# A change to a kernel

A Trainium2 kernel in raw Bass. Each change is traced through the code before it is run; then its result is given, and at the end why.

## The inputs

From the reference program:

~~~python
kernel_name = 'mk_prb_d1_jaxref_r8_260678'
_drawn_inputs = setup_inputs
def setup_inputs(seed: int=0):
    np.random.seed(seed)
    _w = jnp.asarray
    def _L0_attn_setup():
        import jax, jax.numpy as jnp
        import numpy as np
        DIM = 128
        HEADS = 16
        DIM_HEAD = 64
        SOFTCLAMP = 50.0
        def _rmsnorm(x, w):
            eps = jnp.finfo(x.dtype).eps
            var = jnp.mean(jnp.square(x), axis=-1, keepdims=True)
            return x * jax.lax.rsqrt(var + eps) * w
        def _head_rmsnorm(x, gamma):
            norm = jnp.linalg.norm(x, axis=-1, keepdims=True)
            normed = x / jnp.maximum(norm, 1e-12)
            scale = (gamma + 1.0) * DIM_HEAD ** 0.5
            return normed * scale[None, :, None, :]
        key = jax.random.key(seed)
        ks = jax.random.split(key, 7)
        b, n = (4, 256)
        di = HEADS * DIM_HEAD
        s = 0.02
        return {'tokens': jax.random.normal(ks[0], (b, n, DIM), dtype=jnp.float32), 'norm_w': jnp.ones((DIM,), dtype=jnp.float32), 'Wq': jax.random.normal(ks[1], (DIM, di), dtype=jnp.float32) * s, 'Wkv': jax.random.normal(ks[2], (DIM, 2 * di), dtype=jnp.float32) * s, 'Wo': jax.random.normal(ks[3], (di, DIM), dtype=jnp.float32) * s, 'q_gamma': jnp.zeros((HEADS, DIM_HEAD), dtype=jnp.float32), 'k_gamma': jnp.zeros((HEADS, DIM_HEAD), dtype=jnp.float32)}
    _L0_attn_in = _L0_attn_setup()
    def _L0_ffn_setup():
        import jax, jax.numpy as jnp
        import numpy as np
        LORA_DIM = 16
        LORA_TOKEN_INDEX = 1
        B, S, D, H = (4, 256, 128, 512)
        key = jax.random.key(seed)
        ks = jax.random.split(key, 6)
        x = jax.random.normal(ks[0], (B, S, D), dtype=jnp.float32)
        W1 = jax.random.normal(ks[1], (H, D), dtype=jnp.float32) * 0.02
        b1 = jnp.zeros((H,), dtype=jnp.float32)
        W2 = jax.random.normal(ks[2], (D, H), dtype=jnp.float32) * 0.02
        b2 = jnp.zeros((D,), dtype=jnp.float32)
        scale = jnp.asarray(0.001, dtype=jnp.float32)
        return {'x': x, 'W1': W1, 'b1': b1, 'W2': W2, 'b2': b2, 'scale': scale}
    _L0_ffn_in = _L0_ffn_setup()
    _d = {'L0_attn_tokens': _L0_attn_in['tokens'], 'L0_attn_norm_w': _L0_attn_in['norm_w'], 'L0_attn_Wq': _L0_attn_in['Wq'], 'L0_attn_Wkv': _L0_attn_in['Wkv'], 'L0_attn_Wo': _L0_attn_in['Wo'], 'L0_attn_q_gamma': _L0_attn_in['q_gamma'], 'L0_attn_k_gamma': _L0_attn_in['k_gamma'], 'L0_ffn_W1': _L0_ffn_in['W1'], 'L0_ffn_b1': _L0_ffn_in['b1'], 'L0_ffn_W2': _L0_ffn_in['W2'], 'L0_ffn_b2': _L0_ffn_in['b2'], 'L0_ffn_scale': _L0_ffn_in['scale']}
    _x0 = _d['L0_attn_tokens']
    _d['L0_attn_tokens'] = jax.random.normal(jax.random.fold_in(jax.random.key(seed), 1), (32, 256, 128), dtype=_x0.dtype)
    del _x0
    return _d
def setup_inputs(seed=0):
    import zlib
    import numpy as np
    out = dict(_drawn_inputs(seed))
    spreads = {'L0_attn_norm_w': (1.0, 0.6),
     'L0_attn_q_gamma': (0.0, 0.8),
     'L0_attn_k_gamma': (0.0, 0.8),
     'L0_ffn_b1': (0.0, 0.322),
     'L0_ffn_b2': (0.0, 0.1)}
    factors = {'L0_attn_Wq': 3.341, 'L0_attn_Wkv': 2.957, 'L0_attn_Wo': 2.948}
    for name, (base, spread) in spreads.items():
        noise = np.random.default_rng([zlib.crc32(name.encode()), seed]).standard_normal(out[name].shape)
        drawn = base * np.exp(spread * noise) if base else spread * noise
        out[name] = jnp.asarray(drawn.astype(out[name].dtype))
    for name, factor in factors.items():
        out[name] = (out[name] * factor).astype(out[name].dtype)
    return out
~~~

## The kernel

This version passes the check below. Parts that the changes do not touch are left out, as marked.

~~~python
from contextlib import ExitStack
import concourse.bass as bass
from concourse import mybir
F32 = mybir.dt.float32
F32R = mybir.dt.float32r
BF16 = mybir.dt.bfloat16
F16 = mybir.dt.float16
I32 = mybir.dt.int32
ALU = mybir.AluOpType
ACT = mybir.ActivationFunctionType
AX_X = mybir.AxisListType.X
P = 128
HEADS = 16
DH = 64
PAIRS = HEADS // 2
HIDDEN = 512
HC = HIDDEN // P
RANK = 4
BLOCK = 32
ROWS = 2 * BLOCK + 2 * RANK
SOFTCLAMP = 50.0
LN_EPS = 1e-5
RMS_EPS = 2.0 ** -23
NORM2_MIN = 1e-24
RSQRT_SEED = float(0x5F3759DF - (1 << 22) - (1 << 30))
LIFT = 4.1588830833596715
AUX_BANKS = 3
AUX = [
    (0, "k", 2, 1), (0, "k", 3, 1), (0, "oT", 0, -1),
    (1, "xT", 0, 2), (1, "low", 0, 0), (1, "oT", 1, -1),
    (2, "oT", 2, -1), (2, "low", 1, 0), (2, "oT", 3, -1),
    (3, "hid", 0, 0), (3, "hid", 1, 0),
    (4, "q", 0, 2), (4, "q", 1, 2),
    (5, "v", 0, 1), (5, "v", 1, 1),
    (6, "k", 0, 2), (6, "k", 1, 2), (6, "v", 2, 1), (6, "v", 3, 1),
    (7, "q", 2, 2), (7, "q", 3, 2),
]
assert len(AUX) % AUX_BANKS == 0
PER_BATCH = {"xT": 1, "q": 4, "k": 4, "v": 4, "oT": 4, "low": 2, "hid": 2}
STAGE = {3: "load", 2: "turn", 1: "front", 0: "attn", -1: "back"}
SCORE_BANKS = 2
RING = 2
VALUES_LAG = 2
SCALAR_STEPS = [
    [("half",), ("tanh",), ("q", 3, 1), ("exp",), ("k", 2, 1), ("k", 3, 1)],
    [("half",), ("tanh",), ("oT", 0, -1), ("exp",), ("xT", 0, 2)],
    [("half",), ("tanh",), ("oT", 1, -1), ("exp",), ("oT", 2, -1)],
    [("half",), ("tanh",), ("oT", 3, -1), ("exp",), ("hid", 0, 0), ("hid", 1, 0)],
    [("half",), ("tanh",), ("exp",), ("q", 0, 2)],
    [("half",), ("tanh",), ("q", 1, 2), ("exp",), ("v", 0, 1)],
    [("half",), ("tanh",), ("v", 1, 1), ("exp",), ("k", 0, 2), ("k", 1, 2), ("v", 2, 1)],
    [("half",), ("tanh",), ("v", 3, 1), ("exp",), ("q", 2, 2)],
]
VECTOR_STEPS = [
    [("halves",), ("q", 2, 1), ("divide",), ("normalise",), ("q", 3, 1), ("result",), ("sum", 3, 1)],
    [("halves",), ("sum", 4, 1), ("divide",), ("normalise",), ("sum", 5, 1), ("xT", 0, 2), ("low", 0, 0)],
    [("halves",), ("sum", 6, 1), ("sum", 7, 1), ("divide",), ("normalise",), ("seed", 0), ("low", 1, 0), ("seed", 1)],
    [("halves",), ("divide",), ("newton", 0), ("normalise",), ("newton", 1), ("newton", 2), ("newton", 3), ("newton", 4)],
    [("halves",), ("divide",), ("newton", 5), ("newton", 6), ("newton", 7), ("newton", 8), ("normalise",), ("norm_stats",),
     ("q", 0, 2)],
    [("halves",), ("divide",), ("normalise",), ("q", 1, 2), ("sum", 0, 2), ("sum", 1, 2), ("v", 0, 1)],
    [("halves",), ("divide",), ("v", 1, 1), ("normalise",), ("v", 2, 1)],
    [("halves",), ("divide",), ("normalise",), ("v", 3, 1), ("sum", 2, 2)],
]
POOL_STEPS = [
    [("lo",)],
    [("square", 2, 1), ("square", 3, 1), ("lo",)],
    [("bias",), ("lo",)],
    [("select",), ("lo",)],
    [("lo",)],
    [("rstd",), ("lo",)],
    [("norm_apply",), ("lo",)],
    [("square", 0, 2), ("square", 1, 2), ("lo",)],
]
NORMALISE_LEAD = 4
SELECT_SLOT = 0
STORE_SLOT = 2
Y_PRODUCTS = {1: 4, 2: 4, 3: 3, 4: 4, 5: 4, 6: 1, 7: 4}
class Step:
    def __init__(self, half, odd, stages):
        self.half, self.odd, self.stages = half, odd, stages
        self.number = None if not isinstance(half, int) else 2 * half + odd
    def batch(self, ahead):
        m = self.odd + ahead
        return 2 * self.half + m, m % 2, self.half + m // 2
def stages_of(n, batches):
    out = set()
    if 0 <= n < batches:
        out.add("attn")
    if 0 <= n + 1 < batches:
        out.add("front")
    if 0 <= n + 2 < batches:
        out.add("turn")
        if n > -2:
            out.add("norm")
    if 0 <= n + 3 < batches:
        out.add("load")
    if 0 <= n - 1 < batches:
        out.add("back")
    if 0 <= n - 2 < batches:
        out.add("store")
    return out
def block_kernel(nc, tokens, norm_w, wq, wkv, wo, q_gamma, k_gamma, w1, b1, w2, b2, scale, out):
    batches, seq, dim = tokens.shape
    TT = seq // P
    assert dim == P and TT == 2 and wq.shape[1] == HEADS * DH and w1.shape[0] == HIDDEN and batches % 2 == 0
    QK = 2 * HEADS * DH
    QKV = QK + HEADS * DH
    with ExitStack() as ctx:
        def sb(name, shape, dt=F32):
            return ctx.enter_context(nc.sbuf_tensor(name, shape, dt))
        def sem(name):
            return ctx.enter_context(nc.semaphore(name))
        ps_scores = ctx.enter_context(nc.psum_tensor("ps_scores", [P, SCORE_BANKS, 512], F32))
        ps_o = ctx.enter_context(nc.psum_tensor("ps_o", [P, 512], F32))
        ps_aux = ctx.enter_context(nc.psum_tensor("ps_aux", [P, AUX_BANKS, 512], F32))
        ps_n = ctx.enter_context(nc.psum_tensor("ps_n", [P, 512], F32))
        ps_y = ctx.enter_context(nc.psum_tensor("ps_y", [P, 512], F32))
# ... lines 119 to 166 left out
        o_sb = sb("o_sb", [P, 2, TT, HEADS * DH])
        oT = sb("oT", [P, PAIRS, seq])
        sel_raw = sb("sel_raw", [ROWS, 2, P])
        sel_rows = sb("sel_rows", [ROWS, 2, P], F16)
# ... lines 171 to 173 left out
        w2_eff = sb("w2_eff", [P, 2, HC, P])
        hid = sb("hid", [P, 2, HC, seq])
        g_raw = hid[:].rearrange("p a c t -> p a (c t)")
        y_sb = sb("y_sb", [P, 2, TT, P])
        w_loaded = [sem(f"w_loaded{i}") for i in range(3)]
# ... lines 179 to 200 left out
        mid_made = sem("mid_made")
        q_squared = sem("q_squared")
        k_squared = sem("k_squared")
        norm2_made = sem("norm2_made")
        seed_made = sem("seed_made")
        newton_step = sem("newton_step")
        q_scaled = sem("q_scaled")
        qk_normed = sem("qk_normed")
        scores_done = sem("scores_done")
# ... lines 210 to 214 left out
        o_normed = sem("o_normed")
        aux_filled = {k: sem(f"{k}_filled") for k in PER_BATCH}
        xT_split = sem("xT_split")
        xnT_copied = sem("xnT_copied")
        k_copied = sem("k_copied")
        v_hi_made = sem("v_hi_made")
        v_split = sem("v_split")
        half_hi_made = sem("half_hi_made")
        half_lo_made = sem("half_lo_made")
        heads_turned = [sem(f"heads_turned{c}") for c in range(4)]
        oT_copied = sem("oT_copied")
        sel_copied = sem("sel_copied")
        low_made = sem("low_made")
        weff_made = sem("weff_made")
        gelu_done = sem("gelu_done")
        y_filled = sem("y_filled")
        xb2_made = sem("xb2_made")
        y_added = sem("y_added")
        AUX_READ = {"xT": (xT_split, 1), "q": (q_scaled, 1), "k": (k_copied, 1),
                    "v": (v_split, 1),
                    "oT": (oT_copied, 1), "low": (weff_made, 1), "hid": (gelu_done, 2)}
        def wait(eng, s, value):
            if isinstance(value, int) and value <= 0:
                return
            eng.wait_ge(s, value)
        def wait_bank(eng, st, index):
            for back in range(1, 3 * len(AUX)):
                i = index - back * AUX_BANKS
                rounds, j = i // len(AUX), i % len(AUX)
                if rounds < -1:
                    return
                _, kind, k, ahead = AUX[j]
                if STAGE[ahead] in (st.stages if rounds == 0 else st.before):
                    s, per = AUX_READ[kind]
                    wait(eng, s, per * PER_BATCH[kind] * st.batch(ahead + rounds)[0] + per * (k + 1))
                    return
        def aux_tasks(st, slot):
            for i, (s, kind, k, ahead) in enumerate(AUX):
                if s == slot and STAGE[ahead] in st.stages:
                    yield i, kind, k, ahead
        def bank_of(kind, k):
            i = [(what, n) for _, what, n, _ in AUX].index((kind, k))
            return ps_aux[:, i % AUX_BANKS, :]
        def pair_of(st, slot, lag):
            ahead, pair = (0, slot - lag) if slot >= lag else (-1, slot - lag + PAIRS)
            there = "attn" if ahead == 0 else "back"
            return (ahead, pair) if there in st.stages else None
        def pair_of_qk(par, pair):
            return qk[:, par].rearrange("p t (j n) -> p (t j) n", j=2)[:, :, pair * P:(pair + 1) * P]
        def ahead_of(st, slot, lead):
            ahead, pair = (slot + lead) // PAIRS, (slot + lead) % PAIRS
            return (ahead, pair) if STAGE[ahead] in st.stages else None
        def run_all(eng, run):
            for n in range(-2, batches + 2):
                st = Step(n // 2, n % 2, stages_of(n, batches))
                st.before = stages_of(n - 1, batches)
                run(st)
        block = ctx.enter_context(nc.Block())
        @block.sync
        def _(sp):
            def x_of(b):
                return tokens[bass.ds(b, 1)].rearrange("o (t p) d -> p (o t) d", p=P)
            sp.dma_start(x_in[:, 0], tokens[0].rearrange("(t p) d -> p t d", p=P)).then_inc(x_loaded[0], 16)
            sp.dma_start(nw_col[:], norm_w.rearrange("(p o) -> p o", o=1)).then_inc(w_loaded[0], 16)
# ... lines 279 to 284 left out
            sp.dma_start(b1_raw[:], b1.rearrange("(c p) -> c p", p=P)).then_inc(ffn_loaded, 16)
            for j, gamma in enumerate((q_gamma, k_gamma)):
                sp.dma_start(g_raw[:, j], gamma.rearrange("(o h) d -> o (h d)", o=1).to_broadcast([P, HEADS * DH]))\
                    .then_inc(gammas_loaded, 16)
# ... lines 289 to 291 left out
            def load_rows(st):
                b, par, _ = st.batch(1)
                normed, used = [v if isinstance(v, int) else sp.to_reg(v) for v in (b + 1, 3 * b)]
                sp.wait_ge(xn_made, normed)
                if isinstance(b, int) and b == 0:
                    sp.wait_ge(rows_cleared, 1)
                wait(sp, sel_copied, used)
                for j in range(2):
                    for at in range(0, ROWS, BLOCK):
                        sp.dma_start(sel_raw[at:at + 2 * RANK, j], xn[1 + j:4 * RANK + j:2, par, 0])\
                            .then_inc(rows_loaded, 16)
            def turn_heads(st, ahead, pair):
                b, _, _ = st.batch(ahead)
                wait(sp, scores_done, 2 * PAIRS * (b - 1) + 2 * pair + 2)
                for half, made in enumerate((half_hi_made, half_lo_made)):
                    sp.wait_ge(made, PAIRS * b + pair + 1)
                    sp.dma_start(heads_T[:, half, pair].rearrange("p t j n -> p (t j) n"),
                                 halves16[:, pair % 4, half].rearrange("p a n -> p (a n)"),
                                 transpose=True).then_inc(heads_turned[pair % 4], 16)
            def run(st):
                if "load" in st.stages:
                    b, par, _ = st.batch(3)
                    if not (isinstance(b, int) and b < 2):
                        wait(sp, xn_made, b - 1)
                        sp.dma_start(x_in[:, par], x_of(b)).then_inc(x_loaded[par], 16)
                if "attn" in st.stages:
                    b, par, _ = st.batch(0)
                    wait(sp, xb2_made, b - 1)
                    sp.dma_start(x_res[:, par], x_of(b)).then_inc(res_loaded[par], 16)
                for s in range(PAIRS):
                    if "front" in st.stages and s == SELECT_SLOT:
                        load_rows(st)
                    turned = ahead_of(st, s, NORMALISE_LEAD - 1)
                    if turned:
                        turn_heads(st, *turned)
                    if "store" in st.stages and s == STORE_SLOT:
                        b, par, _ = st.batch(-2)
                        wait(sp, y_added, b + 1)
                        sp.dma_start(out[bass.ds(b, 1)].rearrange("o (t p) d -> p (o t) d", p=P),
                                     y_sb[:, par]).then_inc(y_stored[par], 16)
# ... lines 332 to 335 left out
        def _(pe):
            def mm3(o, hi_l, lo_l, hi_r, lo_r, last=True):
                pe.matmul(o, hi_l, hi_r, start=True, stop=False)
                pe.matmul(o, hi_l, lo_r, start=False, stop=False)
                return pe.matmul(o, lo_l, hi_r, start=False, stop=last)
# ... lines 341 to 346 left out
            pe.transpose(ps_o[:, 0:HC], b1_raw[:], ident[0:HC, 0:HC]).then_inc(ffn_turned, 1)
            def aux(st, i, kind, k, ahead):
                wait_bank(pe, st, i)
                bank = ps_aux[:, i % AUX_BANKS, :]
                b, par, _ = st.batch(ahead)
                done = aux_filled[kind]
                if kind == "xT":
                    wait(pe, xn_made, b + 1)
                    for t in range(TT):
                        pe.transpose(bank[:, t * P:(t + 1) * P], xh[:, t], ident[:])
                    for t in range(TT):
                        ins = pe.transpose(bank[:, seq + t * P:seq + (t + 1) * P], xn[:, par, t], ident[:])
                elif kind in ("q", "k"):
                    t, c = k // 2, k % 2 + (0 if kind == "q" else 2)
                    if kind == "q" and k == 0:
                        if isinstance(b, int) and b == 0:
                            pe.wait_ge(w_split, 3)
                        wait(pe, xT_split, b + 1)
                    tok, col = slice(t * P, (t + 1) * P), slice(c * 512, (c + 1) * 512)
                    ins = mm3(bank, xhT_hi[:, par, tok], xhT_lo[:, par, tok], w_hi[:, col], w_lo[:, col])
                elif kind == "v":
                    t, c = k // 2, k % 2
                    tok, col = slice(t * P, (t + 1) * P), slice(QK + c * 512, QK + (c + 1) * 512)
                    ins = mm3(bank, xhT_hi[:, par, tok], xhT_lo[:, par, tok], w_hi[:, col], w_lo[:, col])
                elif kind == "oT":
                    wait(pe, o_normed, PAIRS * b + 2 * k + 2)
                    for j in range(2):
                        for t in range(TT):
                            at = (2 * k + j) * P
                            ins = pe.transpose(bank[:, (j * TT + t) * P:(j * TT + t + 1) * P],
                                               o_sb[:, par, t, at:at + P], ident[:])
                elif kind == "low":
                    wait(pe, low_made, 2 * b + k + 1)
                    rows = low1[:].rearrange("p a b -> p (a b)") if k == 0 else low2[:].rearrange("p a b c -> p (a b c)")
                    ins = pe.matmul(bank, sel_rows[:, 1, :], rows, start=True, stop=True)
                elif kind == "hid":
                    if k == 0:
                        wait(pe, weff_made, 2 * b + 1)
                    for j in range(2):
                        ins = pe.matmul(bank[:, j * seq:(j + 1) * seq], w1_eff[:, 2 * k + j], xnT[:, b % 3],
                                        start=True, stop=True)
                ins.then_inc(done, 1)
            def scores(st, pair):
                b, par, _ = st.batch(0)
                wait(pe, heads_turned[pair % 4], 32 * ((PAIRS * b + pair) // 4 + 1))
                wait(pe, clamp_done, PAIRS * b + pair)
                hi, lo, q, k = 0, 1, 0, 1
                for t in range(TT):
                    for i, (left, right) in enumerate(((hi, hi), (lo, hi), (hi, lo))):
                        for odd in range(2):
                            rows = slice(DH * odd, DH * odd + DH)
                            ins = pe.matmul(ps_scores[:, odd, t * seq:(t + 1) * seq],
                                            heads_T[rows, left, pair, t, k], heads_T[rows, right, pair, :, q],
                                            start=(i == 0), stop=(i == 2))
                            if t == TT - 1 and i == 2:
                                ins.then_inc(scores_done, 1)
            def values(st, s, ahead, pair):
                b, par, _ = st.batch(ahead)
                if pair == 0:
                    wait(pe, v_split, 4 * b + 4)
                wait(pe, lo_made, PAIRS * b + pair + 1)
                wait(pe, o_normed, PAIRS * b + pair)
                n = st.batch(0)[0]
                wait(pe, qk_normed, min(PAIRS * n + s - 1 + NORMALISE_LEAD + 1, PAIRS * batches))
                if s == 3:
                    wait(pe, seed_made, min(2 * (n + 2), 2 * batches))
                if s in (4, 5):
                    wait(pe, newton_step, min(9 * (n + 2) - (4 if s == 4 else 0), 9 * batches))
                buf = pair % RING
                for j in range(2):
                    h = 2 * pair + j
                    hi = probs[:, buf, j].bitcast(BF16)[:, 1::2]
                    for t in range(TT):
                        at = (t * 2 + j) * (DH + 1)
                        full = ps_o[:, at:at + DH + 1]
                        for u in range(TT):
                            col = slice(u * seq + t * P, u * seq + (t + 1) * P)
                            pe.matmul(full, hi[:, col], v_hi[:, par, u, h], start=(u == 0), stop=False)
                            pe.matmul(full[:, 0:DH], hi[:, col], v_lo[:, par, u, h], start=False, stop=False)
                            ins = pe.matmul(full, probs_lo[:, buf, j, col], v_hi[:, par, u, h],
                                            start=False, stop=(u == TT - 1))
                ins.then_inc(attended, 1)
            def result(st, first, count):
                b, par, _ = st.batch(-1)
                n = HC + PAIRS
                for j in range(first, first + count):
                    t, i = j // n, j % n
                    tok, pair = slice(t * P, (t + 1) * P), i - HC
                    o = ps_y[:, tok]
                    if j == 0:
                        wait(pe, gelu_done, 4 * b + 4)
                        wait(pe, y_added, b)
                    if t == 0 and pair >= 0 and pair % 2 == 0:
                        wait(pe, oT_copied, 4 * b + pair // 2 + 1)
                    if pair < 0:
                        ins = pe.matmul(o, hid[:, par, i, tok], w2_eff[:, par, i], start=(i == 0), stop=False)
                    else:
                        ins = pe.matmul(o, oT[:, pair, tok], wo_sb[:, pair], start=False, stop=(i == n - 1))
                if first + count == TT * n:
                    ins.then_inc(y_filled, 1)
            def run(st):
                if st.number == 0:
                    pe.wait_ge(consts_loaded, 16 * 3)
                for s in range(PAIRS):
                    if "attn" in st.stages:
                        scores(st, s)
                    late = pair_of(st, s, VALUES_LAG)
                    if late:
                        values(st, s, *late)
                    for task in aux_tasks(st, s):
                        aux(st, *task)
                    if "back" in st.stages and s in Y_PRODUCTS:
                        result(st, sum(Y_PRODUCTS.get(i, 0) for i in range(s)), Y_PRODUCTS[s])
            run_all(pe, run)
        @block.scalar
        def _(act):
            def tanh(st, pair):
                b, _, _ = st.batch(0)
                wait(act, scores_done, 2 * PAIRS * b + 2 * pair + 2)
                wait(act, probs_done, PAIRS * b + pair)
                nc.scalar.activation(clamped[:].rearrange("p j n -> p (j n)"),
                                     ps_scores[:].rearrange("p j n -> p (j n)"), ACT.Tanh).then_inc(clamp_done, 1)
            def exp(st, pair):
                b, _, _ = st.batch(0)
                wait(act, clamp_done, PAIRS * b + pair + 1)
                wait(act, attended, PAIRS * b + pair + 1 - RING)
                nc.scalar.activation(probs[:, pair % RING].rearrange("p j n -> p (j n)"),
                                     clamped[:].rearrange("p j n -> p (j n)"), ACT.Exp, bias=LIFT,
                                     scale=SOFTCLAMP * DH ** -0.5).then_inc(probs_done, 1)
            def half(st, ahead, pair):
                b, _, _ = st.batch(ahead)
                act.wait_ge(qk_normed, PAIRS * b + pair + 1)
                wait(act, heads_turned[pair % 4], 32 * ((PAIRS * b + pair) // 4))
                nc.scalar.copy(halves16[:, pair % 4, 0].rearrange("p a n -> p (a n)"), ps_n[:]).then_inc(half_hi_made, 1)
            def aux(st, kind, k, ahead):
                b, par, _ = st.batch(ahead)
                bank = bank_of(kind, k)
                act.wait_ge(aux_filled[kind], PER_BATCH[kind] * b + k + 1)
                if kind == "xT":
                    nc.scalar.copy(xhT_hi[:, par], bank[:, 0:seq])
                    nc.scalar.copy(xnT[:, b % 3], bank[:, seq:2 * seq]).then_inc(xnT_copied, 1)
                elif kind == "q":
                    wait(act, norm2_made, 8 * (b - 1) + 4 * (k // 2) + k % 2 + 1)
                    nc.scalar.activation(sq_q[:, k], bank, ACT.Square).then_inc(q_squared, 1)
                elif kind == "k":
                    if k == 0:
                        wait(act, qk_normed, PAIRS * (b - 1))
                    t, c = k // 2, 2 + k % 2
                    nc.scalar.copy(qk[:, par, t, c * 512:(c + 1) * 512], bank).then_inc(k_copied, 1)
                elif kind == "v":
                    if k == 0:
                        wait(act, attended, PAIRS * (b - 1))
                    t, c = k // 2, k % 2
                    nc.scalar.copy(v_hi[:, par, t, 8 * c:8 * c + 8, 0:DH],
                                   bank.rearrange("p (h d) -> p h d", d=DH)).then_inc(v_hi_made, 1)
                elif kind == "oT":
                    nc.scalar.copy(oT[:, 2 * k:2 * k + 2], bank.rearrange("p (j t) -> p j t", j=2))\
                        .then_inc(oT_copied, 1)
                elif kind == "hid":
                    for j in range(2):
                        c = 2 * k + j
                        nc.scalar.activation(hid[:, par, c], bank[:, j * seq:(j + 1) * seq], ACT.Gelu,
                                             bias=b1_col[:, c:c + 1]).then_inc(gelu_done, 1)
            def run(st):
                for s in range(PAIRS):
                    for what, *k in SCALAR_STEPS[s]:
                        if what == "tanh":
                            if "attn" in st.stages:
                                tanh(st, s)
                        elif what == "exp":
                            if "attn" in st.stages:
                                exp(st, s)
                        elif what == "half":
                            normed = ahead_of(st, s, NORMALISE_LEAD - 1)
                            if normed:
                                half(st, *normed)
                        elif STAGE[k[1]] in st.stages:
                            aux(st, what, *k)
            for c in range(3):
                part = slice(c * HEADS * DH, (c + 1) * HEADS * DH)
                act.wait_ge(w_scaled, c + 1)
                nc.scalar.copy(w_hi[:, part], w_raw[:, part]).then_inc(w_hi_made, 1)
            act.wait_ge(ffn_turned, 1)
            nc.scalar.copy(b1_col[:], ps_o[:, 0:HC]).then_inc(ffn_copied, 1)
            nc.scalar.copy(w1T[:].rearrange("p a b -> p (a b)"), ps_scores[:, 0]).then_inc(ffn_copied, 1)
            nc.scalar.copy(w2T[:].rearrange("p a b -> p (a b)"), ps_scores[:, 1]).then_inc(ffn_copied, 1)
            act.wait_ge(ffn_copied, 3)
            run_all(act, run)
        @block.vector
        def _(dve):
            v = nc.vector
            v.memset(v_hi[:, :, :, :, DH:DH + 1], 1.0)
            def norm_stats(st, ahead):
                b, par, half = st.batch(ahead)
                dve.wait_ge(x_loaded[par], 16 * (half + 1))
                for t in range(TT):
                    v.bn_stats(stats[:, t], x_in[:, par, t]).then_inc(stats_made, 1)
            def norm_var(st, ahead):
                b, _, _ = st.batch(ahead)
                dve.wait_ge(stats_made, 2 * b + 2)
                wait(dve, xn_made, b)
                v.memset(scratch[:], 0.0)
                for t in range(TT):
                    v.bn_aggr(mean_var[:, t], stats[:, t]).then_inc(meanvar_made, 1)
            def xT_lo(st, bank):
                b, par, _ = st.batch(2)
                dve.wait_ge(xnT_copied, b + 1)
                v.tensor_tensor(xhT_lo[:, par], bank[:, 0:seq], xhT_hi[:, par].bitcast(F32), ALU.subtract).then_inc(xT_split, 1)
            def sum_squares(st, k, ahead):
                b, _, _ = st.batch(ahead)
                t, c = k // 4, k % 4
                if c < 2:
                    squares = sq_q[:, 2 * t + c]
                    dve.wait_ge(q_squared, 4 * b + 2 * t + c + 1)
                else:
                    squares = sq_k[:, c - 2]
                    dve.wait_ge(k_squared, 4 * b + 2 * t + c - 1)
                v.tensor_reduce(norm2[:, 8 * k:8 * k + 8], squares.rearrange("p (h d) -> p h d", d=DH),
                                AX_X, ALU.add).then_inc(norm2_made, 1)
            def seed(st, k):
                b, _, _ = st.batch(1)
                if k == 0:
                    dve.wait_ge(norm2_made, 8 * b + 8)
                    wait(dve, newton_step, 9 * b)
                    v.tensor_scalar(minus_half_norm2, norm2[:], NORM2_MIN, -0.5, ALU.max, ALU.mult)\
                        .then_inc(seed_made, 1)
                else:
                    dve.wait_ge(seed_made, 2 * b + 1)
                    v.tensor_scalar(newton_r[:].bitcast(I32), minus_half_norm2.bitcast(I32), -0.5, RSQRT_SEED,
                                    ALU.mult, ALU.add).then_inc(seed_made, 1)
            def newton(st, k):
                b, _, _ = st.batch(1)
                if k == 0:
                    dve.wait_ge(seed_made, 2 * b + 2)
                wait(dve, newton_step, 9 * b + k)
                if k % 3 == 0:
                    v.tensor_tensor(newton_a, newton_r[:], minus_half_norm2, ALU.mult).then_inc(newton_step, 1)
                elif k % 3 == 1:
                    v.tensor_tensor(newton_a, newton_a, newton_r[:], ALU.mult).then_inc(newton_step, 1)
                else:
                    if k == 8:
                        wait(dve, qk_normed, PAIRS * b)
                    v.scalar_tensor_tensor(rnorm if k == 8 else newton_r[:], newton_a, 1.5, newton_r[:],
                                           ALU.add, ALU.mult).then_inc(newton_step, 1)
            def normalise(st, ahead, pair):
                b, par, _ = st.batch(ahead)
                if pair == 0:
                    dve.wait_ge(newton_step, 9 * b + 9)
                    dve.wait_ge(q_scaled, 4 * b + 4)
                    dve.wait_ge(k_copied, 4 * b + 4)
                wait(dve, half_lo_made, PAIRS * b + pair)
                r = rnorm.rearrange("p (a h) -> p a h", h=HEADS)[:, :, 2 * pair:2 * pair + 2]
                v.tensor_tensor(ps_n[:].rearrange("p (a h d) -> p a h d", h=2, d=DH),
                                pair_of_qk(par, pair).rearrange("p a (h d) -> p a h d", d=DH),
                                r.unsqueeze(3).to_broadcast([P, 2 * TT, 2, DH]), ALU.mult).then_inc(qk_normed, 1)
            def halves(st, ahead, pair):
                b, _, _ = st.batch(ahead)
                dve.wait_ge(half_hi_made, PAIRS * b + pair + 1)
                v.tensor_tensor(halves16[:, pair % 4, 1].rearrange("p a n -> p (a n)"), ps_n[:],
                                halves16[:, pair % 4, 0].rearrange("p a n -> p (a n)"), ALU.subtract)\
                    .then_inc(half_lo_made, 1)
            def divide(st, ahead, pair):
                b, par, _ = st.batch(ahead)
                got = ps_o[:, 0:4 * (DH + 1)].rearrange("p (a d) -> p a d", d=DH + 1)
                dve.wait_ge(attended, PAIRS * b + pair + 1)
                v.reciprocal(rden[:, pair % 2], got[:, :, DH]).then_inc(rden_made, 1)
                dve.wait_ge(rden_made, PAIRS * b + pair + 1)
                if pair == 0:
                    wait(dve, aux_filled["oT"], 4 * (b - 1))
                v.tensor_tensor(o_sb[:, par, :, pair * P:(pair + 1) * P].rearrange("p t (j d) -> p t j d", d=DH),
                                got[:, :, 0:DH].rearrange("p (t j) d -> p t j d", j=2),
                                rden[:, pair % 2].rearrange("p (t j) -> p t j", j=2).unsqueeze(3)
                                .to_broadcast([P, TT, 2, DH]), ALU.mult).then_inc(o_normed, 1)
            def result(st):
                b, par, half = st.batch(-2)
                dve.wait_ge(y_filled, b + 1)
                dve.wait_ge(xb2_made, b + 1)
                wait(dve, y_stored[par], 16 * half)
                v.tensor_tensor(y_sb[:, par].rearrange("p t d -> p (t d)"), ps_y[:, 0:seq],
                                x_b2[:].rearrange("p t d -> p (t d)"), ALU.add).then_inc(y_added, 1)
            def aux(st, kind, k, ahead):
                b, par, _ = st.batch(ahead)
                bank = bank_of(kind, k)
                if kind == "xT":
                    xT_lo(st, bank)
                elif kind == "q":
                    dve.wait_ge(q_squared, 4 * b + k + 1)
                    if k == 0:
                        wait(dve, qk_normed, PAIRS * (b - 1))
                    t, c = k // 2, k % 2
                    v.tensor_tensor(qk[:, par, t, c * 512:(c + 1) * 512], bank, g_bc[:, c * 512:(c + 1) * 512],
                                    ALU.mult).then_inc(q_scaled, 1)
                elif kind == "v":
                    dve.wait_ge(v_hi_made, 4 * b + k + 1)
                    t, c = k // 2, k % 2
                    v.tensor_tensor(v_lo[:, par, t, 8 * c:8 * c + 8], bank.rearrange("p (h d) -> p h d", d=DH),
                                    v_hi[:, par, t, 8 * c:8 * c + 8, 0:DH], ALU.subtract).then_inc(v_split, 1)
                elif kind == "low":
                    dve.wait_ge(aux_filled["low"], 2 * b + k + 1)
                    if k == 1:
                        wait(dve, y_filled, b - 1)
                    o, base = (w1_eff[:], w1T) if k == 0 else (w2_eff[:, par], w2T)
                    v.scalar_tensor_tensor(o, bank.rearrange("p (c n) -> p c n", c=HC), scale_col[:, 0:1], base[:],
                                           ALU.mult, ALU.add)\
                        .then_inc(weff_made, 1)
            def product_of_scales():
                dve.wait_ge(gammas_loaded, 16 * 2)
                v.tensor_scalar(g_raw, g_raw, 1.0, None, ALU.add).then_inc(gammas_made, 1)
                dve.wait_ge(gammas_made, 1)
                v.scalar_tensor_tensor(g_bc[:], g_raw[:, 0], DH / SOFTCLAMP, g_raw[:, 1],
                                       ALU.mult, ALU.mult).then_inc(gammas_made, 1)
            def run(st):
                if st.number == 0:
                    dve.wait_ge(consts_loaded, 16 * 3)
                for s in range(PAIRS):
                    for what, *k in VECTOR_STEPS[s]:
                        if what == "divide":
                            late = pair_of(st, s, VALUES_LAG)
                            if late:
                                divide(st, *late)
                        elif what == "result":
                            if "store" in st.stages:
                                result(st)
                        elif what == "halves":
                            normed = ahead_of(st, s, NORMALISE_LEAD - 1)
                            if normed:
                                halves(st, *normed)
                        elif what == "normalise":
                            now = ahead_of(st, s, NORMALISE_LEAD)
                            if now:
                                normalise(st, *now)
                        elif what == "seed":
                            if "front" in st.stages:
                                seed(st, *k)
                        elif what == "newton":
                            if "front" in st.stages:
                                newton(st, *k)
                        elif what == "norm_stats":
                            if "load" in st.stages:
                                norm_stats(st, 3)
                                norm_var(st, 3)
                        elif STAGE[k[1]] in st.stages:
                            if what == "sum":
                                sum_squares(st, *k)
                            else:
                                aux(st, what, *k)
            first = Step(-1, 0, ())
            norm_stats(first, 2)
            norm_var(first, 2)
            for c in range(3):
# ... lines 697 to 710 left out
        def _(pool):
            g = nc.gpsimd
            def norm_rstd(st, ahead):
                b, _, _ = st.batch(ahead)
                pool.wait_ge(meanvar_made, 2 * b + 2)
                wait(pool, rstd_made, b)
                g.tensor_scalar(var_eps[:, 0], mean_var[:, :, 1], LN_EPS, None, ALU.add).then_inc(vareps_made, 1)
                g.tensor_scalar(var_eps[:, 1], mean_var[:, :, 1], 1.0 + RMS_EPS, RMS_EPS * LN_EPS,
                                ALU.mult, ALU.add).then_inc(vareps_made, 1)
                pool.wait_ge(vareps_made, 2 * b + 2)
                wait(pool, xn_made, b)
                g.tensor_tensor(rstd[:].rearrange("p a b -> p (a b)"), var_eps[:].rearrange("p a b -> p (a b)"),
                                minus_half[:], ALU.pow).then_inc(rstd_made, 1)
            def norm_apply(st, ahead):
                b, par, _ = st.batch(ahead)
                pool.wait_ge(rstd_made, b + 1)
                wait(pool, aux_filled["xT"], b)
                wait(pool, rows_loaded, 16 * 6 * (b - 1))
                g.tensor_tensor(x_mid[:], x_in[:, par], mean_var[:, :, 0:1].to_broadcast([P, TT, P]), ALU.subtract)\
                    .then_inc(mid_made, 1)
                pool.wait_ge(mid_made, b + 1)
                g.tensor_tensor(xn[:, par], x_mid[:], rstd[:, 0].unsqueeze(2).to_broadcast([P, TT, P]), ALU.mult)
                g.tensor_tensor(xh[:], x_mid[:], rstd[:, 1].unsqueeze(2).to_broadcast([P, TT, P]), ALU.mult)\
                    .then_inc(xn_made, 1)
            def select(st):
                b, _, _ = st.batch(1)
                pool.wait_ge(rows_loaded, 16 * 6 * (b + 1))
                wait(pool, aux_filled["low"], 2 * b)
                g.tensor_copy(sel_rows[:], sel_raw[:]).then_inc(sel_copied, 1)
                pool.wait_ge(sel_copied, 3 * b + 1)
# ... lines 741 to 773 left out
            def square(st, k, ahead):
                b, par, _ = st.batch(ahead)
                t, c = k // 2, 2 + k % 2
                part = qk[:, par, t, c * 512:(c + 1) * 512]
                pool.wait_ge(k_copied, 4 * b + k + 1)
                wait(pool, norm2_made, 8 * b + 4 * t + c - 3)
                g.tensor_tensor(sq_k[:, k % 2], part, part, ALU.mult).then_inc(k_squared, 1)
            def lo_part(st, pair):
                b, _, _ = st.batch(0)
                buf = pair % RING
                pool.wait_ge(probs_done, PAIRS * b + pair + 1)
                g.tensor_tensor(probs_lo[:, buf].rearrange("p j n -> p (j n)"), probs[:, buf].rearrange("p j n -> p (j n)"),
                                probs[:, buf].rearrange("p j n -> p (j n)").bitcast(BF16)[:, 1::2],
                                ALU.subtract).then_inc(lo_made, 1)
            def add_bias(st):
                b, par, half = st.batch(-1)
                pool.wait_ge(res_loaded[par], 16 * (half + 1))
                wait(pool, y_added, b)
                g.tensor_tensor(x_b2[:], x_res[:, par], b2_bc[:].unsqueeze(1).to_broadcast([P, TT, P]),
                                ALU.add).then_inc(xb2_made, 1)
            def run(st):
                if st.number == 0:
                    pool.wait_ge(consts_loaded, 16 * 3)
                for s in range(PAIRS):
                    for what, *k in POOL_STEPS[s]:
                        if what == "lo":
                            if "attn" in st.stages:
                                lo_part(st, s)
                        elif what == "square":
                            if STAGE[k[1]] in st.stages:
                                square(st, *k)
                        elif what == "bias":
                            if "back" in st.stages:
                                add_bias(st)
                        elif what == "select":
                            if "front" in st.stages:
                                select(st)
                        elif what == "rstd":
                            if "load" in st.stages:
                                norm_rstd(st, 3)
                        elif what == "norm_apply":
                            if "load" in st.stages:
                                norm_apply(st, 3)
            run_all(pool, run)
_INS = ["L0_attn_tokens", "L0_attn_norm_w", "L0_attn_Wq", "L0_attn_Wkv", "L0_attn_Wo", "L0_attn_q_gamma",
        "L0_attn_k_gamma", "L0_ffn_W1", "L0_ffn_b1", "L0_ffn_W2", "L0_ffn_b2", "L0_ffn_scale"]
def kernel(**inputs):
# ... lines 821 to 826 left out
    for name in _INS:
# ... lines 828 to 831 left out
        args.append(nc.dram_tensor(f"in_{name}_dram", a.shape, _mybir.dt.from_np(a.dtype), kind="ExternalInput").ap())
    shape = tuple(inputs["L0_attn_tokens"].shape)
    out = nc.dram_tensor("out_0_dram", shape, _mybir.dt.float32, kind="ExternalOutput").ap()
# ... lines 835 to 838 left out
~~~

## The check

Each version is built for the chip and then run in the instruction-level simulator with its race detector on. The run must end, and the outputs must be finite and agree with the reference within bounds. A version can fail by a data race, a semaphore race, a deadlock, NaN or inf, wrong values, a read of memory that it has not written, or a refusal by the build. The simulator fills memory that was never written with NaN and refuses most reads of bytes that still belong to an earlier tile. The race detector takes semaphore waits and drains, with what follows from them, as order. Queue order serves between TensorE's matmuls and transposes, except in the row-tile case below; on another engine it does not order a compute instruction's write after an earlier compute instruction's read, whatever the distance. It also counts as data races, when nothing orders them, two engines on one PSUM bank and 32-partition quadrant, reads included; two matmuls from different row tiles of one tiling mode into one bank and quadrant; and two Pool instructions in which different Q7 cores both read or both write the same 16 partitions, the cores being counted from each operand's start partition. A wait on an engine's compute instruction covers its earlier compute instructions. Most reads of SBUF or PSUM bytes last written under another tensor's name are refused, padding included.

## Change 1, to the kernel above

~~~diff
--- before.py
+++ after.py
@@ -25,16 +25,17 @@
 RSQRT_SEED = float(0x5F3759DF - (1 << 22) - (1 << 30))
 LIFT = 4.1588830833596715
 AUX_BANKS = 3
-AUX = [
-    (0, "k", 2, 1), (0, "k", 3, 1), (0, "oT", 0, -1),
-    (1, "xT", 0, 2), (1, "low", 0, 0), (1, "oT", 1, -1),
-    (2, "oT", 2, -1), (2, "low", 1, 0), (2, "oT", 3, -1),
-    (3, "hid", 0, 0), (3, "hid", 1, 0),
-    (4, "q", 0, 2), (4, "q", 1, 2),
-    (5, "v", 0, 1), (5, "v", 1, 1),
-    (6, "k", 0, 2), (6, "k", 1, 2), (6, "v", 2, 1), (6, "v", 3, 1),
-    (7, "q", 2, 2), (7, "q", 3, 2),
+TENSOR_STEPS = [
+    [("scores",), ("values",), ("k", 2, 1), ("k", 3, 1), ("oT", 0, -1)],
+    [("scores",), ("values",), ("xT", 0, 2), ("low", 0, 0), ("y", 2), ("oT", 1, -1), ("y", 2)],
+    [("scores",), ("values",), ("oT", 2, -1), ("low", 1, 0), ("y", 2), ("oT", 3, -1), ("y", 2)],
+    [("scores",), ("values",), ("hid", 0, 0), ("hid", 1, 0), ("y", 3)],
+    [("scores",), ("values",), ("q", 0, 2), ("q", 1, 2), ("y", 4)],
+    [("scores",), ("values",), ("v", 0, 1), ("v", 1, 1), ("y", 4)],
+    [("scores",), ("values",), ("k", 0, 2), ("k", 1, 2), ("y", 2), ("v", 2, 1), ("v", 3, 1)],
+    [("scores",), ("values",), ("q", 2, 2), ("q", 3, 2), ("y", 3)],
 ]
+AUX = [(s, *task) for s, tasks in enumerate(TENSOR_STEPS) for task in tasks if len(task) == 3]
 assert len(AUX) % AUX_BANKS == 0
 PER_BATCH = {"xT": 1, "q": 4, "k": 4, "v": 4, "oT": 4, "low": 2, "hid": 2}
 STAGE = {3: "load", 2: "turn", 1: "front", 0: "attn", -1: "back"}
@@ -42,25 +43,26 @@
 RING = 2
 VALUES_LAG = 2
 SCALAR_STEPS = [
-    [("half",), ("tanh",), ("q", 3, 1), ("exp",), ("k", 2, 1), ("k", 3, 1)],
-    [("half",), ("tanh",), ("oT", 0, -1), ("exp",), ("xT", 0, 2)],
-    [("half",), ("tanh",), ("oT", 1, -1), ("exp",), ("oT", 2, -1)],
-    [("half",), ("tanh",), ("oT", 3, -1), ("exp",), ("hid", 0, 0), ("hid", 1, 0)],
-    [("half",), ("tanh",), ("exp",), ("q", 0, 2)],
-    [("half",), ("tanh",), ("q", 1, 2), ("exp",), ("v", 0, 1)],
-    [("half",), ("tanh",), ("v", 1, 1), ("exp",), ("k", 0, 2), ("k", 1, 2), ("v", 2, 1)],
-    [("half",), ("tanh",), ("v", 3, 1), ("exp",), ("q", 2, 2)],
+    [("half", 3), ("tanh",), ("q", 3, 1), ("exp",), ("k", 2, 1), ("k", 3, 1)],
+    [("half", 3), ("tanh",), ("oT", 0, -1), ("exp",), ("xT", 0, 2)],
+    [("half", 3), ("tanh",), ("oT", 1, -1), ("exp",), ("oT", 2, -1)],
+    [("half", 3), ("tanh",), ("oT", 3, -1), ("exp",), ("half", 4), ("hid", 0, 0), ("hid", 1, 0)],
+    [("tanh",), ("exp",), ("q", 0, 2)],
+    [("half", 3), ("tanh",), ("q", 1, 2), ("exp",), ("v", 0, 1), ("v", 1, 1)],
+    [("half", 3), ("tanh",), ("exp",), ("k", 0, 2), ("k", 1, 2), ("v", 2, 1)],
+    [("half", 3), ("tanh",), ("v", 3, 1), ("exp",), ("q", 2, 2)],
 ]
 VECTOR_STEPS = [
-    [("halves",), ("q", 2, 1), ("divide",), ("normalise",), ("q", 3, 1), ("result",), ("sum", 3, 1)],
-    [("halves",), ("sum", 4, 1), ("divide",), ("normalise",), ("sum", 5, 1), ("xT", 0, 2), ("low", 0, 0)],
-    [("halves",), ("sum", 6, 1), ("sum", 7, 1), ("divide",), ("normalise",), ("seed", 0), ("low", 1, 0), ("seed", 1)],
-    [("halves",), ("divide",), ("newton", 0), ("normalise",), ("newton", 1), ("newton", 2), ("newton", 3), ("newton", 4)],
-    [("halves",), ("divide",), ("newton", 5), ("newton", 6), ("newton", 7), ("newton", 8), ("normalise",), ("norm_stats",),
+    [("halves", 3), ("q", 2, 1), ("q", 3, 1), ("divide",), ("normalise",), ("result",), ("sum", 4, 1)],
+    [("halves", 3), ("divide",), ("normalise",), ("sum", 5, 1), ("sum", 6, 1), ("xT", 0, 2), ("low", 0, 0)],
+    [("halves", 3), ("divide",), ("normalise",), ("sum", 7, 1), ("seed", 0), ("seed", 1), ("low", 1, 0)],
+    [("halves", 3), ("divide",), ("newton", 0), ("normalise",), ("newton", 1), ("newton", 2), ("newton", 3), ("newton", 4),
+     ("halves", 4)],
+    [("divide",), ("newton", 5), ("newton", 6), ("newton", 7), ("newton", 8), ("normalise",), ("norm_stats",),
      ("q", 0, 2)],
-    [("halves",), ("divide",), ("normalise",), ("q", 1, 2), ("sum", 0, 2), ("sum", 1, 2), ("v", 0, 1)],
-    [("halves",), ("divide",), ("v", 1, 1), ("normalise",), ("v", 2, 1)],
-    [("halves",), ("divide",), ("normalise",), ("v", 3, 1), ("sum", 2, 2)],
+    [("halves", 3), ("divide",), ("normalise",), ("q", 1, 2), ("sum", 0, 2), ("v", 0, 1)],
+    [("halves", 3), ("v", 1, 1), ("divide",), ("normalise",), ("sum", 1, 2), ("v", 2, 1)],
+    [("halves", 3), ("divide",), ("normalise",), ("v", 3, 1), ("sum", 2, 2), ("sum", 3, 2)],
 ]
 POOL_STEPS = [
     [("lo",)],
@@ -75,7 +77,6 @@
 NORMALISE_LEAD = 4
 SELECT_SLOT = 0
 STORE_SLOT = 2
-Y_PRODUCTS = {1: 4, 2: 4, 3: 3, 4: 4, 5: 4, 6: 1, 7: 4}
 class Step:
     def __init__(self, half, odd, stages):
         self.half, self.odd, self.stages = half, odd, stages
@@ -230,9 +231,9 @@
         y_filled = sem("y_filled")
         xb2_made = sem("xb2_made")
         y_added = sem("y_added")
-        AUX_READ = {"xT": (xT_split, 1), "q": (q_scaled, 1), "k": (k_copied, 1),
-                    "v": (v_split, 1),
-                    "oT": (oT_copied, 1), "low": (weff_made, 1), "hid": (gelu_done, 2)}
+        AUX_READ = {"xT": [(xT_split, 1)], "q": [(q_scaled, 1), (q_squared, 1)], "k": [(k_copied, 1)],
+                    "v": [(v_split, 1)],
+                    "oT": [(oT_copied, 1)], "low": [(weff_made, 1)], "hid": [(gelu_done, 2)]}
         def wait(eng, s, value):
             if isinstance(value, int) and value <= 0:
                 return
@@ -245,15 +246,13 @@
                     return
                 _, kind, k, ahead = AUX[j]
                 if STAGE[ahead] in (st.stages if rounds == 0 else st.before):
-                    s, per = AUX_READ[kind]
-                    wait(eng, s, per * PER_BATCH[kind] * st.batch(ahead + rounds)[0] + per * (k + 1))
+                    for s, per in AUX_READ[kind]:
+                        wait(eng, s, per * PER_BATCH[kind] * st.batch(ahead + rounds)[0] + per * (k + 1))
                     return
-        def aux_tasks(st, slot):
-            for i, (s, kind, k, ahead) in enumerate(AUX):
-                if s == slot and STAGE[ahead] in st.stages:
-                    yield i, kind, k, ahead
+        def aux_index(kind, k):
+            return [(what, n) for _, what, n, _ in AUX].index((kind, k))
         def bank_of(kind, k):
-            i = [(what, n) for _, what, n, _ in AUX].index((kind, k))
+            i = aux_index(kind, k)
             return ps_aux[:, i % AUX_BANKS, :]
         def pair_of(st, slot, lag):
             ahead, pair = (0, slot - lag) if slot >= lag else (-1, slot - lag + PAIRS)
@@ -447,16 +446,22 @@
             def run(st):
                 if st.number == 0:
                     pe.wait_ge(consts_loaded, 16 * 3)
+                made = 0
                 for s in range(PAIRS):
-                    if "attn" in st.stages:
-                        scores(st, s)
-                    late = pair_of(st, s, VALUES_LAG)
-                    if late:
-                        values(st, s, *late)
-                    for task in aux_tasks(st, s):
-                        aux(st, *task)
-                    if "back" in st.stages and s in Y_PRODUCTS:
-                        result(st, sum(Y_PRODUCTS.get(i, 0) for i in range(s)), Y_PRODUCTS[s])
+                    for what, *k in TENSOR_STEPS[s]:
+                        if what == "scores":
+                            if "attn" in st.stages:
+                                scores(st, s)
+                        elif what == "values":
+                            late = pair_of(st, s, VALUES_LAG)
+                            if late:
+                                values(st, s, *late)
+                        elif what == "y":
+                            if "back" in st.stages:
+                                result(st, made, k[0])
+                            made += k[0]
+                        elif STAGE[k[1]] in st.stages:
+                            aux(st, aux_index(what, k[0]), what, *k)
             run_all(pe, run)
         @block.scalar
         def _(act):
@@ -517,7 +522,7 @@
                             if "attn" in st.stages:
                                 exp(st, s)
                         elif what == "half":
-                            normed = ahead_of(st, s, NORMALISE_LEAD - 1)
+                            normed = ahead_of(st, s, *k)
                             if normed:
                                 half(st, *normed)
                         elif STAGE[k[1]] in st.stages:
@@ -630,7 +635,7 @@
                 if kind == "xT":
                     xT_lo(st, bank)
                 elif kind == "q":
-                    dve.wait_ge(q_squared, 4 * b + k + 1)
+                    dve.wait_ge(aux_filled["q"], 4 * b + k + 1)
                     if k == 0:
                         wait(dve, qk_normed, PAIRS * (b - 1))
                     t, c = k // 2, k % 2
@@ -668,7 +673,7 @@
                             if "store" in st.stages:
                                 result(st)
                         elif what == "halves":
-                            normed = ahead_of(st, s, NORMALISE_LEAD - 1)
+                            normed = ahead_of(st, s, *k)
                             if normed:
                                 halves(st, *normed)
                         elif what == "normalise":
~~~

### Trace

1. The hunks in order.
- `AUX` is now derived from `TENSOR_STEPS`; `("y", n)` entries are interleaved with the aux tasks. Touches `ps_aux` bank assignment, `ps_y`, `oT_copied`.
- `SCALAR_STEPS`: `half` carries a lead; `("half", 4)` ends up in slot 3 and slot 4 has none; `("v", 1, 1)` moves from slot 6 to slot 5.
- `VECTOR_STEPS`: `halves` carries a lead in the same way; `("q", 3, 1)` moves ahead of `divide`; the `sum` tasks shift; `("v", 1, 1)` moves ahead of `divide`.
- `Y_PRODUCTS` is removed.
- `AUX_READ` holds lists; `"q"` waits on `q_scaled` and `q_squared`.
- `wait_bank` loops over the list; `aux_index` replaces `aux_tasks`.
- TensorE `run` walks `TENSOR_STEPS` with the counter `made`.
- ScalarE and VectorE `run` pass the lead to `ahead_of`.
- VectorE `aux` for `"q"` waits on `aux_filled["q"]` instead of `q_squared`.

2. The derived `AUX`. Three-element tasks in order: k2, k3, oT0, xT, low0, oT1, oT2, low1, oT3, hid0, hid1, q0, q1, v0, v1, k0, k1, v2, v3, q2, q3. That is 21 entries, identical to the old list, and `("y", n)` has length 2 and is filtered out. Banks: q0 index 11, bank 2; q1 index 12, bank 0; q2 index 19, bank 1; q3 index 20, bank 2. The assert holds.

3. The `y` counts: 2+2+2+2+3+4+4+2+3 = 24 = `TT * n`, so `y_filled` is raised once, in slot 7. Slot 1 runs j = 0, 1, then oT1, then j = 2, 3 (all four are `hid` products). Slot 2 runs oT2, low1, then j = 4, 5 (pairs 0, 1; wait `oT_copied >= 4b+1`), oT3, then j = 6, 7 (pairs 2, 3; wait `4b+2`). Does any of these wait on a transpose issued later? oT0 was filled in slot 0 and oT1 in slot 1, so both counts depend on earlier TensorE work. Slot 3 has j = 8 (pair 4, `4b+3`) and j = 10 (pair 6, `4b+4`), after oT2 and oT3. The `start=True` at j = 12 still follows j = 11 in matmul order. This part is consistent.

4. The two readers of a q bank. TensorE ends the task with `ins.then_inc(done, 1)`, where `done = aux_filled["q"]`. ScalarE does `act.wait_ge(aux_filled[kind], PER_BATCH[kind] * b + k + 1)` and then `nc.scalar.activation(sq_q[:, k], bank, ACT.Square).then_inc(q_squared, 1)`. VectorE runs `v.tensor_tensor(qk[...], bank, g_bc[...], ALU.mult).then_inc(q_scaled, 1)`. Both read all 128 partitions of the same `ps_aux` bank. The removed line `dve.wait_ge(q_squared, 4 * b + k + 1)` put VectorE's read after ScalarE's. The new line waits only for the matmul. The Trainium skill, PSUM — Partial Sum Buffer, states that two engines on one bank and quadrant collide, reads against reads included, and the check counts this as a data race. The question is whether another chain of waits orders the two reads.

5. The first step, n = -2. `stages_of(-2)` gives "turn" and "load" only. In slots 0 to 3 all tasks with ahead 1, 0 or -1 are skipped; `half`, `halves` and `normalise` need "attn" or "front" and are skipped too.
- TensorE: xT in slot 1, q0 and q1 in slot 4, k0 and k1 in slot 6, q2 and q3 in slot 7, all for b = 0.
- ScalarE: xT copy (`xnT_copied` = 1), Square q0 in slot 4, Square q1 in slot 5, k0 and k1 copies in slot 6, Square q2 in slot 7.
- VectorE: `xT_lo` in slot 1, `norm_stats` and `norm_var` for batch 1, then q0 in slot 4, q1 in slot 5.

6. What VectorE's q0 read of bank 2 follows. It waits on `aux_filled["q"] >= 1`; `wait(dve, qk_normed, PAIRS * (b - 1))` has value -8 and emits nothing. Earlier waits in this step: `xnT_copied >= 1`, which covers ScalarE only up to the xT copy, issued before Square q0; `x_loaded`, `stats_made`, `xn_made >= 1`. `xn_made` comes from Pool's `norm_apply` for batch 0, which is not issued by `run_all` (its `norm_apply(st, 3)` starts at batch 1); those prologue lines are left out, as are VectorE's lines 697 to 710. TensorE's xT waits on `xn_made >= 1` and q0 follows it, so that increment precedes Square q0 and cannot cover it. Nothing places VectorE's read after ScalarE's.

7. The other direction. ScalarE's Square q0 waits on `aux_filled["q"] >= 1`; `wait(act, norm2_made, 8 * (b - 1) + 0 + 0 + 1)` is -7 and is dropped. The matmul behind that count waited on `xT_split >= 1`, which covers VectorE up to `xT_lo`, before its q0 read. `q_scaled` is never waited on by ScalarE. So both engines are released by the same increment and read `ps_aux[:, 2]` with no order between them. This is an unordered pair of reads on one bank in all four quadrants.

8. The same for q1 on bank 0 at b = 0: VectorE's read precedes `("sum", 0, 2)`, and that sum waits only for `q_squared >= 1`. ScalarE's q1 wait on `norm2_made` is -6 and is dropped. Unordered again. In a middle step, VectorE's q0 in slot 4 follows `("halves", 4)` and `divide`, which cover ScalarE's `("half", 4)` in slot 3 and an older `exp`; Square q0 comes after both. The conflict recurs through the later batches, up to b = 31 at n = 29.

9. The added `q_squared` wait in `wait_bank` orders TensorE's next write after both readers. For v1 (index 14, bank 2) at n = -1 the previous user is q0 of batch 1: `q_scaled >= 5` and `q_squared >= 5`. It closes the write-after-read gap that the removed wait would have opened, and leaves the two reads unordered with respect to each other.

10. The leads. `ahead_of(st, 3, 4)` gives (0, 7), the same pair that slot 4 with lead 3 gave. ScalarE's `half` waits on `qk_normed >= 8b+8`, raised by slot 3's `normalise` (3 + 4 = 7), which precedes `("halves", 4)` on VectorE. Each pair is still handled once and in order, so the counts of `half_hi_made` and `half_lo_made` are unchanged. At n = -2 the call gives "attn" and is skipped.

11. The sums. Per batch the order is 0 (slot 5), 1 (slot 6), 2 and 3 (slot 7), then 4, 5, 6, 7 in slots 0 to 2 of the next step, and `seed 0` follows sum 7. Sum 3 needs `k_squared >= 4b+2`, from Pool's `("square", 1, 2)` in slot 7, which waits on `norm2_made >= 8b`, already reached. Sum 6 in slot 1 needs `k_squared >= 4b+3`; Pool's square 2 waits on `norm2_made >= 8b+3`, met by sum 2. These waits form no cycle. In step -2, k0 needs bank 0 free: `q_scaled >= 2` and `q_squared >= 2`, both raised in slot 5.

12. Weighing. No new operand or allocation is added, so the build should accept the kernel. The waits of step -2 can all be met up to slot 4, so no deadlock comes earlier. The first fault is the pair of reads of `ps_aux[:, 2]` by ScalarE's Square and VectorE's multiply for q0 of batch 0; it follows from missing order and so holds on every schedule. A deadlock in later steps was not found and would come after it. The forecast is a failure by PSUM bank conflict, reported as a data race.

Verdict before the run: it fails with a data race (chance of passing: 3 in 100).

### Result

The version failed with a data race.

~~~text
PsumBankConflict: PSUM bank conflict (core 0): Activation READ(ps_aux) and the earlier DVE READ(ps_aux) both use PSUM bank 5, partitions 0-31, and nothing orders them: the earlier instruction is DVE instruction #21 and engine Activation is only synchronized with DVE instructions through #15.
Prior Instruction I-20293 : DVE TensorTensor wait:S[q_filled]>=1 out=[dt.float32@qk_set:[[8192, 128], [1, 512]]] in=[dt.float32@ps_aux_set+1024:[[1536, 128], [1, 512]], dt.float32@g_bc_set:[[1024, 128], [1, 512]]] op=AluOpType.mult  update:S[q_scaled]++1
Current Instruction I-16464 : ACT Activation wait:S[q_filled]>=1 out=[dt.float32@sq_q_set:[[2048, 128], [1, 512]]] in=[dt.float32@ps_aux_set+1024:[[1536, 128], [1, 512]], 0, 1, 0] func=ActivationFunctionType.Square  update:S[q_squared]++1
~~~

## Trying a fix

Steps 4 to 8 found this fault: the message's unordered reads of `ps_aux`, PSUM bank 5, partitions 0-31, are DVE instruction #21's multiply and the Activation Square, both released by `q_filled` >= 1. VectorE's `q_squared` wait must return; only that edited line is at fault.

~~~diff
--- before.py
+++ after.py
@@ -636,5 +636,5 @@
                     xT_lo(st, bank)
                 elif kind == "q":
-                    dve.wait_ge(aux_filled["q"], 4 * b + k + 1)
+                    dve.wait_ge(q_squared, 4 * b + k + 1)
                     if k == 0:
                         wait(dve, qk_normed, PAIRS * (b - 1))
~~~

Each VectorE multiply now follows the Square on its bank, for all four q tasks. The risk is a cycle at the moved `("q", 3, 1)`: Square q3 needs slot 0's `tanh`, whose scores need only clamps and head turns of earlier slots, so nothing waits on the later `divide`. The other moved sums, `half` and `halves` keep their counts and order. The doubled wait in `wait_bank` is harmless. A hidden second fault is possible but was not found. Chance of passing: 89 in 100.

The patched version passed the check.

The run confirms that restoring the `q_squared` wait ends the conflict, and the check found no second fault behind it; the patched version was not run on a chip. The patch cures the fault. It gives up the overlap of the Square and the multiply on each q bank, and the rest of the change stays. The `(q_squared, 1)` entry in `AUX_READ` is now redundant, since `q_scaled` follows the Square.

## Why change 1 failed

The rule stands in the check and in the Trainium skill, PSUM — Partial Sum Buffer: two engines on one bank and quadrant collide, reads against reads included. That page reports `PSUM_COLLISION` and wrong data for colliding readers, so a chip would be harmed when the reads overlap (not run). Before the change, VectorE's wait on `q_squared`, raised by the Square itself, kept the two reads apart.

The trace in hindsight. Steps 4 to 7 decided it: step 4 named the removed `q_squared` wait and the rule, step 5 found q0 of batch 0 at n = −2, and steps 6 and 7 excluded order in both directions. Step 6 touched left-out Pool and VectorE prologue lines but closed through TensorE's printed `wait(pe, xn_made, b + 1)`; the message confirms that no order existed. The q1 conflict of step 8 is the same fault, removed by the same wait; the first run stopped before it. The patched version keeps `TENSOR_STEPS`, the leads and the slots of the `sum` tasks, and its pass agrees with steps 2, 3, 10 and 11 in the simulator.

To carry over. When a change points a second engine's wait at the producer's semaphore instead of the first reader's, check whether both engines access the same PSUM bank and quadrant and, if so, whether another chain of waits still orders the two. Extra waits on the next writer do not order the two reads against each other.
